# A change to a kernel

A Trainium2 kernel in Tile. Each change is traced through the code before it is run; then its result is given, and at the end why.

## The inputs

The reference program's inputs, by name, type and shape:

~~~text
x: float32 [4096, 512]
adj: int32 [4096, 4096]
L0_gnn_WQ: float32 [512, 512]
L0_gnn_WK: float32 [512, 512]
L0_gnn_WV: float32 [512, 512]
L0_gnn_we: float32 [1, 64]
L0_gnn_be: float32 [1]
L1_gnn_W_self: float32 [512, 512]
L1_gnn_b_self: float32 [512]
L1_gnn_W_nb: float32 [512, 512]
L1_gnn_b_nb: float32 [512]
L1_gnn_W_comb: float32 [1024, 512]
L1_gnn_b_comb: float32 [512]
~~~

## The kernel

This version passes the check below. Parts that the changes do not touch are left out, as marked.

~~~python
from contextlib import ExitStack
import concourse.bass as bass
import concourse.tile as tile
from concourse import mybir
from concourse.bass import ds, ts
from concourse.masks import make_identity
from concourse._compat import with_exitstack
F32 = mybir.dt.float32
BF16 = mybir.dt.bfloat16
I32 = mybir.dt.int32
AF = mybir.ActivationFunctionType
ALU = mybir.AluOpType
# ... lines 13 to 15 left out
P = 128
D = 512
# ... lines 18 to 25 left out
    st = pool.tile([P, n, 6], F32, tag="ln_st", name="ln_st")
# ... lines 27 to 69 left out
):
    nc = tc.nc
    N = x.shape[0]
    KT = N // P
# ... lines 74 to 82 left out
    dram = ctx.enter_context(tc.tile_pool(name="dram", bufs=1, space=DRAM))
# ... lines 84 to 94 left out
    with ExitStack() as l0:
# ... lines 96 to 99 left out
        with ExitStack() as pa:
# ... lines 101 to 113 left out
            for name, w in (("wq", wqT), ("wk", wkT), ("wv", wvT)):
                t = wp.tile([P, NC, D], F32, tag=name, name=name)
                nc.sync.dma_start(t, w.rearrange("(c p) f -> p c f", p=P))
                ws.append(t)
# ... lines 118 to 142 left out
                        pm = psm.tile([P, TB * P], F32, tag="pm", name="pm")
# ... lines 144 to 167 left out
                    pm = psm.tile([P, H, HD], F32, tag="pm", name="pv")
# ... lines 169 to 196 left out
        with ExitStack() as pb:
            bp = pb.enter_context(tc.tile_pool(name="b", bufs=2))
# ... lines 199 to 202 left out
            def load_tile(g, qt):
                qT = bp.tile([P, 2, P], F32, tag="qT", name="qT")
                nc.sync.dma_start(qT, qT_d[g, qt])
                xg = bp.tile([P, 2 * P], F32, tag="xg", name="xg")
                nc.sync.dma_start(xg, x[ts(qt, P), ts(g, 2 * P)])
# ... lines 208 to 214 left out
                return qT, xg, am
# ... lines 216 to 283 left out
            def values(u, k, hT):
# ... lines 285 to 297 left out
                if gi == NG - 1:
# ... lines 299 to 304 left out
                    if pr == 1 and s == 1:
                        xo = bp.tile([P, 2 * P], F32, tag="xo", name="xo")
                        nc.vector.scalar_tensor_tensor(
                            xo, u["o"], 1.0 / H, u["xg"], ALU.mult, ALU.add
                        )
                        nc.gpsimd.dma_start(x1_d[ts(qt, P), ts(g, 2 * P)], xo)
# ... lines 311 to 314 left out
            for ti in range(len(tiles) + 1):
                for pr in range(2):
                    u = None
                    if ti < len(tiles):
                        g, qt = tiles[ti]
                        if pr == 0:
                            qT, xg, am = loaded
# ... lines 322 to 324 left out
                        u = {
                            "at": (g, qt, pr), "qT": qT, "xg": xg, "am": am, "o": o,
# ... lines 327 to 364 left out
    with ExitStack() as l1:
# ... lines 366 to 372 left out
        with ExitStack() as pf:
# ... lines 374 to 380 left out
            with tc.tile_pool(name="foldtmp", bufs=1) as ft:
# ... lines 382 to 392 left out
                        pm = psm.tile([P, D], F32, tag="pm", name="pmw")
# ... lines 394 to 399 left out
                    pm = psm.tile([P, D], F32, tag="pm", name="pmb")
# ... lines 401 to 416 left out
                pg = psm.tile([P, D], F32, tag="pm", name="pg")
                pr_ = psm.tile([P, D], F32, tag="pm", name="pr")
# ... lines 419 to 425 left out
        with ExitStack() as pc:
            cp = pc.enter_context(tc.tile_pool(name="c", bufs=3))
# ... lines 428 to 465 left out
FIRST = 4
GMAX = 10
DENSE = 8
MAGIC = 0x5F3759DF
def stats_of(nc, pool, x, mv):
    st = pool.tile([P, 6], F32, tag="st_s", name="st_s")
# ... lines 472 to 483 left out
):
    nc = tc.nc
    N = x.shape[0]
    KT = N // P
    TB = 2
    NB = KT // TB
    dram = ctx.enter_context(tc.tile_pool(name="sdram", bufs=1, space=DRAM))
# ... lines 491 to 493 left out
    X1_d = dram.tile([N, 2, D], F32, tag="X1_d", name="X1_d")
    cp = ctx.enter_context(tc.tile_pool(name="sconst", bufs=1))
# ... lines 496 to 533 left out
        for at in (HALF_R - N, HALF_R - N // 2, END_R)
# ... lines 535 to 554 left out
    with ExitStack() as pa:
# ... lines 556 to 565 left out
        st = [dict() for _ in range(KT)]
# ... lines 567 to 570 left out
        def load_adj(t):
            halves = []
            for j in range(2):
# ... lines 574 to 579 left out
                halves.append(at)
# ... lines 581 to 654 left out
        def masks(t, j):
# ... lines 656 to 660 left out
            st[t].setdefault("mk", []).append(mk)
# ... lines 662 to 677 left out
        def stats(t):
# ... lines 679 to 721 left out
            pv = ps.tile([P, D], F32, tag="pm", name="pv")
# ... lines 723 to 726 left out
                vs = pool.tile([P, D], F32, tag="gs", name="vs")
# ... lines 728 to 814 left out
        for t in range(XB):
            stats(t)
# ... lines 817 to 819 left out
        for t in range(XB, 2 * XB - 1):
            stats(t)
# ... lines 822 to 826 left out
        for t in range(KT):
# ... lines 828 to 853 left out
            on(stats, t + 2 * XB - 1)
# ... lines 855 to 877 left out
        def more_values(n):
            for t in late_v[:n]:
                at = END_R + len(written) % 4 * D
                written.append(
# ... lines 882 to 900 left out
        pts = [psm.tile([P, HF], F32, tag="pm", name="r_pt") for k in range(2)]
# ... lines 902 to 904 left out
        pps = [psm.tile([P, HF], F32, tag="pm", name="r_pp") for k in range(2)]
# ... lines 906 to 947 left out
        pp = psm.tile([P, 2, KT], F32, tag="pm", name="r_pm")
# ... lines 949 to 960 left out
    with ExitStack() as pb:
        gp = pb.enter_context(tc.tile_pool(name="sg", bufs=4))
        bp = pb.enter_context(tc.tile_pool(name="sb", bufs=2))
        xp = pb.enter_context(tc.tile_pool(name="sbx", bufs=8))
        psq = pb.enter_context(tc.tile_pool(name="spsq", bufs=2, space=PSUM))
        pst = pb.enter_context(tc.tile_pool(name="spst2", bufs=2, space=PSUM))
        psm = pb.enter_context(tc.tile_pool(name="spsm2", bufs=3, space=PSUM))
        psk = pb.enter_context(tc.tile_pool(name="spsk", bufs=1, space=PSUM))
        pb.enter_context(tc.manual_schedule())
        def gather(dst, src, idx, at=0):
# ... lines 971 to 974 left out
            if at:
                beyond.append(last[0])
# ... lines 977 to 979 left out
        def put_rows(dst, r, src):
# ... lines 981 to 988 left out
            puts.append(new)
# ... lines 990 to 1000 left out
        st = [dict() for _ in range(KT)]
        def rows(r):
# ... lines 1003 to 1008 left out
            else:
                km = xp.tile([P, ROWX], F32, tag="km", name="km", bufs=8)
                gather(km, K_d[:, :], perm[:, r : r + 1], D)
            st[r].update(km=km, xg=km[:, M_X:ROWX])
        def query_norm(r):
# ... lines 1014 to 1017 left out
            nc.scalar.activation(
                s["hq"], s["xg"], AF.Relu, bias=smeta[:, r, M_LN + 1 - M_DEG : M_LN + 2 - M_DEG],
# ... lines 1020 to 1031 left out
        def key_gathers(r):
# ... lines 1033 to 1035 left out
            for g0 in range(1, S, GRP):
                g = min(GRP, S - g0)
                if r in fused:
# ... lines 1039 to 1041 left out
                    for i in range(g):
                        todo.append((kv[:, i, :], K_d[:, :], sidx[:, r, g0 + i : g0 + i + 1]))
                    tiles.append((kv[:, :, D:], g0, g))
                    continue
                kg = gp.tile([P, GRP, D], F32, tag="kg", name="kg")
                for i in range(g):
                    todo.append((kg[:, i, :], K_d[:, :], sidx[:, r, g0 + i : g0 + i + 1], D))
                tiles.append((kg[:, :g, :], g0, g))
            st[r]["kg"] = tiles
            return todo
        def value_gathers(r):
            s = st[r]
            s["o"] = xp.tile([P, D], F32, tag="o", name="o", bufs=3)
            return [(s["o"][:, ts(h, HD)], V_h, s["vi"][:, h : h + 1]) for h in range(H)]
        V_h = K_d.rearrange("n (a d) -> (n a) d", d=HD)
        def own_values(r):
            s = st[r]
            s["o"] = xp.tile([P, D], F32, tag="o", name="o", bufs=3)
            if r in wide:
                nc.scalar.copy(s["o"], s["own"][:, 0:D])
            else:
                gather(s["o"], K_d[:, :], perm[:, r : r + 1])
        def scores(r, within):
            s = st[r]
            sc = bp.tile([P, LIST, H], F32, tag="sc", name="sc", bufs=1)
            for kk, g0, g in s["kg"]:
                pr = bp.tile([P, GRP, D], F32, tag="pr", name="pr", bufs=1)
                nc.vector.tensor_tensor(
                    pr[:, :g, :], s["q"].unsqueeze(1).to_broadcast([P, g, D]), kk, ALU.mult
                )
                nc.vector.tensor_reduce(
                    sc[:, g0 : g0 + g, :],
                    pr[:, :g, :].rearrange("p g (h d) -> p g h d", h=H), AX.X, ALU.add,
                )
                if g0:
                    within()
                    within = lambda: None
            s["sc"] = sc
        def winners(r):
            s = st[r]
            S = CAPS[r]
            sc = s["sc"]
            idf = s["km"][:, D : D + LIST]
            pen = s["km"][:, D + M_PEN : D + M_PEN + LIST]
            nc.vector.tensor_tensor(
                sc[:, :S, :], sc[:, :S, :], pen[:, :S].unsqueeze(2).to_broadcast([P, S, H]),
                ALU.add,
            )
            m = bp.tile([P, H], F32, tag="m", name="m")
            nc.vector.tensor_reduce(
                m, sc[:, :S, :].rearrange("p s h -> p h s"), AX.X, ALU.max
            )
            mb = m.unsqueeze(1).to_broadcast([P, S, H])
            if r in fused:
                best = psk.tile([P, LISTV, H], F32, tag="best", name="best")[:, :S, :]
                nc.vector.scalar_tensor_tensor(
                    best, sc[:, :S, :], -TIE, mb, ALU.add, ALU.is_ge,
                    accum_out=cnts[:, r : r + 1],
                )
                for k in range(1, S):
                    nc.vector.copy_predicated(
                        s["o"].rearrange("p (h d) -> p h d", h=H),
                        best[:, k, :].bitcast(I32).unsqueeze(2).to_broadcast([P, H, HD]),
                        big[:, ds(others(r) + (k - 1) * 2 * D, D)].rearrange(
                            "p (h d) -> p h d", h=H
                        ),
                    )
                return
            nc.vector.scalar_tensor_tensor(
                sc[:, :S, :], sc[:, :S, :], -TIE, mb, ALU.add, ALU.is_ge,
                accum_out=cnts[:, r : r + 1],
            )
            nc.vector.tensor_tensor(
                sc[:, :S, :], sc[:, :S, :], idf[:, :S].unsqueeze(2).to_broadcast([P, S, H]),
                ALU.mult,
            )
            win = bp.tile([P, H], F32, tag="win", name="win")
            nc.vector.tensor_reduce(
                win, sc[:, :S, :].rearrange("p s h -> p h s"), AX.X, ALU.add
            )
            nc.vector.tensor_scalar(win, win, float(N - 1), float(VKX // HD), ALU.min, ALU.mult)
# ... lines 1123 to 1133 stand in the diff
                nc.scalar.activation(junk, xo, AF.Copy, scale=-1.0 / D, accum_out=q[:, 0:1])
                nc.scalar.activation(junk, xo, AF.Square, bias=q[:, 0:1], accum_out=q[:, 1:2])
                nc.scalar.activation(q[:, 2:3], q[:, 1:2], AF.Sqrt, bias=epsb, scale=1.0 / D)
                nc.scalar.activation(q[:, 3:4], q[:, 1:2], AF.Identity, bias=epsh, scale=-0.5 / D)
                s.update(xo=xo, sq=q, hn=junk)
                return
            mv = bp.tile([P, 2], F32, tag="mv1", name="mv1")
            stats_of(nc, bp, xo, mv)
            v = bp.tile([P, 1], F32, tag="v1", name="v1")
            nc.vector.tensor_scalar(v, mv[:, 1:2], EPS, None, ALU.add)
            rs = bp.tile([P, 1], F32, tag="rs1", name="rs1")
            nc.scalar.activation(rs, v, AF.Sqrt)
            s.update(xo=xo, mv=mv, v=v, rs=rs)
        def layer1_inverse(r):
            q = st[r]["sq"]
            nc.vector.reciprocal(q[:, 4:5], q[:, 2:3])
        def layer1_norm(r):
            s = st[r]
            if "sq" in s:
                xo, q = s["xo"], s["sq"]
                nc.scalar.activation(q[:, 5:6], q[:, 4:5], AF.Square)
                nc.scalar.activation(q[:, 5:6], q[:, 5:6], AF.Identity, bias=three, scale=q[:, 3:4])
                nc.scalar.activation(q[:, 6:7], q[:, 4:5], AF.Copy, scale=q[:, 5:6])
                nc.scalar.activation(q[:, 7:8], q[:, 6:7], AF.Copy, scale=q[:, 0:1])
                nc.scalar.activation(s["hn"], xo, AF.Relu, bias=q[:, 7:8], scale=q[:, 6:7])
                return
            xo, mv, v, rs = (s[k] for k in ("xo", "mv", "v", "rs"))
            nc.vector.reciprocal(rs, rs)
            newton(nc, bp, v, rs, 1, 1)
            nb = bp.tile([P, 1], F32, tag="nb1", name="nb1")
            nc.vector.scalar_tensor_tensor(nb, mv[:, 0:1], -1.0, rs, ALU.mult, ALU.mult)
            hn = bp.tile([P, D], F32, tag="hn1", name="hn1", bufs=3)
            nc.scalar.activation(hn, xo, AF.Relu, bias=nb, scale=rs)
            s["hn"] = hn
        def layer1_turn(r):
            st[r]["hnp"] = transposed(st[r]["hn"])
        def layer1_copy(r):
            s = st[r]
            s["hT1"] = bp.tile([P, NC, P], F32, tag="hT1", name="hT1")
            nc.scalar.copy(s["hT1"], s["hnp"])
        def layer1(r):
            s = st[r]
            s["pg"] = psm.tile([P, D], F32, tag="pm", name="pg")
            project(s["pg"], s["hT1"], wN)
            s["pr"] = own_product(s)
        def own_product(s):
            pr = psm.tile([P, D], F32, tag="pm", name="pr")
            nc.tensor.matmul(pr, ones[0:1, :], bb[0:1, :], start=True, stop=False)
            for c in range(NC):
                nc.tensor.matmul(pr, s["hT1"][:, c, :], wS[:, c, :], start=False, stop=(c == NC - 1))
            return pr
        def layer1_move(r):
            s = st[r]
            s["gs"] = bp.tile([P, D], F32, tag="gs", name="gs")
            nc.scalar.copy(s["gs"], s["pg"])
        def layer1_out(r):
            s = st[r]
            own = bp.tile([P, D], F32, tag="own", name="own")
            nc.vector.scalar_tensor_tensor(
                own, s["gs"], smeta[:, r, M_RD + 1 - M_DEG : M_RD + 2 - M_DEG], s["pr"],
                ALU.mult, ALU.add,
            )
            nc.sync.dma_start(X1_d[ts(r, P), 1, :], own)
        def scatter(r):
            put_rows(G_d[:, :], r, st[r]["gs"])
            st[r] = None
        def load_bias():
            for k in range(2):
                fb = bp.tile([P, D], F32, tag="own", name="fb")
                for c in range(NC):
                    nc.vector.tensor_copy(
                        fb[:, ts(c, P)], bcs[k][:, c : c + 1].to_broadcast([P, P])
                    )
                fbs.append(fb)
        fbs = []
        biased = []
        def fold(k, i):
            pm = psm.tile([P, D], F32, tag="pm", name="pmw")
            if i < NC:
                left = F[:, ds(2 * k * NC, NC), ts(i, P)]
            else:
                left = fbs[k].rearrange("p (c q) -> p c q", q=P)
            project(pm, left, F[:, ds((2 * k + 1) * NC, NC), :])
            if i < NC:
                nc.scalar.copy((wS, wN)[k][:, i, :], pm)
            else:
                biased.append(pm)
        def fold_bias():
            for pm in biased:
                nc.vector.tensor_tensor(bb, pm, bb, ALU.add)
        between = {
            1: [(1, i) for i in range(NC)], 2: [(0, i) for i in range(NC)],
            3: [(1, NC), (0, NC)],
        }
        def dense_words():
            wg = gp.tile([P, DENSE, SEG], F32, tag="kg", name="wg")
            for r in range(DENSE):
                gather(wg[:, r, :], W_d[:, :], perm[:, r : r + 1])
            return wg
        def dense_turn(wg):
            wT = wp.tile([P, 2, DENSE, P], I32, tag="w_a", name="wT")
            for a in range(0, DENSE, 2):
                pt = pst.tile([P, NC, P], F32, tag="tr", name="tr")
                for h in range(2):
                    for b in range(2):
                        nc.tensor.transpose(pt[:, 2 * h + b, :], wg[:, a + b, ts(h, P)], ident)
                nc.vector.tensor_copy(
                    wT[:, :, a : a + 2, :], pt.rearrange("p (h b) q -> p h b q", h=2)
                )
            return wT
        fused, apart = list(range(VTILE, KT)), list(range(VTILE))
        turns = apart[:FIRST]
        left, last_tiles, m = apart[FIRST:], fused[-3:], KT - FIRST - 3
        n = m - len(left)
        for k in range(m):
            f = (k + 1) * n // m
            turns.append(fused[f - 1] if f > k * n // m else left.pop(0))
        turns += last_tiles
        pos = {r: p for p, r in enumerate(turns)}
        OWN0 = (LISTV - 1) * 2 * D
        OWNS = (KT * D - OWN0) // VKX
        wide = [r for r in fused if r not in last_tiles and pos[r] > 7]
        big = room
        def others(r):
            return (CAPS[KT - 5] - 1) * 2 * D if r >= KT - 4 and r % 2 == 0 else 0
        plan = {k: {} for k in ("value", "stats", "turn", "layer1", "move")}
        ready, tail = [], []
        for r in turns:
            p = pos[r]
            if r in fused:
                ready.append((p + 1, p, r))
            else:
                v = p + 3 if p + 2 > FIRST and turns[p + 2] in apart else p + 2
                plan["value"][r] = v
                ready.append((v + 1, p, r))
        i = 0
        while ready:
            ripe = sorted(e for e in ready if e[0] <= i)
            for e in ripe[: 2 if i >= KT - 4 else 1]:
                ready.remove(e)
                r = e[2]
                plan["stats"][r] = i
                plan["turn"][r] = t = i if i >= KT - 2 else i + 1
                if t + 1 < KT - 1:
                    plan["layer1"][r] = t + 1
                    plan["move"][r] = t + 2
                else:
                    tail.append(r)
            i += 1
        def on(step, i):
            if 0 <= i < KT:
                return step(turns[i])
            return []
        def late(step, kind, i, *args):
            out_ = []
            for r in turns:
                if plan[kind].get(r) == i:
                    out_ += step(r, *args) or []
            return out_
        def tail_turn(r):
            k = tail.index(r)
            at = HALF_R + TAIL0 + k * D
            st[r]["hT1"] = room[:, at : at + D].rearrange("p (c q) -> p c q", q=P)
            nc.scalar.copy(st[r]["hT1"], st[r]["hnp"])
        def tail_product(r):
            s = st[r]
            s["pg"] = psm.tile([P, D], F32, tag="pm", name="pg")
            project(s["pg"], s["hT1"], wN)
        def tail_move(r):
            s = st[r]
            s["gs"] = gsl[tail.index(r) // GRP][:, tail.index(r) % GRP]
            nc.scalar.copy(s["gs"], s["pg"])
            put_rows(G_d[:, :], r, s["gs"])
        TAIL0 = KT * D // 2 - len(tail) * D
        for i in range(-5, KT):
            if i == -3:
                load_fold(0)
            if i == 0:
                load_bias()
            if i == 1:
                wS = wp.tile([P, NC, D], F32, tag="w_b", name="swS")
                wN = bp.tile([P, NC, D], F32, tag="swN", name="swN", bufs=1)
            a, b = on(key_gathers, i), late(value_gathers, "value", i)
            while a or b:
                for q, n in ((a, max(1, round(len(a) / max(1, len(b))))), (b, 1)):
                    for g in q[:n]:
                        gather(*g)
                    del q[:n]
            on(rows, i + 5)
            late(layer1_move, "move", i)
            on(query_copy, i + 2)
            late(layer1_copy, "layer1", i)
            early = [r for r in tail if plan["turn"][r] == i - 1]
            for r in early:
# ... lines 1328 to 1336 stand in the diff
                fold(*part)
            late(layer1, "layer1", i)
            for r in early:
                tail_product(r)
            if i in (-2, -1, 0):
                n = 2
                for t in late_v[:n]:
                    w = values_out(t, values(t, psm), bp, nc.sync)
                    for g in beyond:
                        tc.declare_no_dep(w.ins, g.ins, reason="other columns")
                    written.append(w)
                del late_v[:n]
# ... lines 1349 to 1356 stand in the diff
            late(scatter, "move", i)
            if i == KT - 2:
# ... lines 1359 to 1380 stand in the diff
            e = r
            while e < KT and CAPS[e] == CAPS[r]:
                e += 1
            nc.vector.tensor_scalar(
                over[:, r:e], smeta[:, r:e, 0], float(CAPS[r] - 1), 256.0, ALU.is_gt, ALU.mult
            )
            r = e
        nc.vector.tensor_scalar(cnts, cnts, float(H), 256.0, ALU.not_equal, ALU.mult)
        nc.vector.tensor_tensor(over, over, cnts, ALU.max)
        nc.vector.tensor_tensor(over, over, flags, ALU.max)
        fm = bp.tile([P, 1], F32, tag="fm", name="fm", bufs=1)
        nc.vector.tensor_reduce(fm, over, AX.X, ALU.max)
        nc.vector.tensor_scalar(fm, fm, 256.0, None, ALU.is_ge)
        fps = psk.tile([P, LISTV, H], F32, tag="best", name="fps")[0:1, 0, 0:1]
        nc.tensor.matmul(fps, fm, ones[:, 0:1], start=True, stop=True)
        fi = cp.tile([1, 1], I32, tag="fi", name="fi")
        nc.vector.tensor_copy(fi, fps)
        wT = dense_turn(wg)
        for r in tail:
            s = st[r]
            s["pr"] = own_product(s)
            layer1_out(r)
    with ExitStack() as pd:
        dp = pd.enter_context(tc.tile_pool(name="sd", bufs=4))
        gp = pd.enter_context(tc.tile_pool(name="sdg", bufs=3))
        psd = pd.enter_context(tc.tile_pool(name="spsd", bufs=1, space=PSUM))
        order = pd.enter_context(ExitStack())
        order.enter_context(tc.manual_schedule())
        dacc = [psd.tile([P, D], F32, tag=f"da{r}", name="da") for r in range(DENSE)]
        masks, keys = {}, {}
        def dense_mask(s):
            mk = gp.tile([P, 2, DENSE, P], F32, tag="mk", name="mk")
            nc.vector.tensor_scalar(
                mk.rearrange("p h b q -> p (h b q)").bitcast(I32),
                wT.rearrange("p h b q -> p (h b q)"), 22 - s, 0x40000000,
                ALU.logical_shift_left, ALU.bitwise_and,
            )
            masks[s] = mk
        def dense_keys(s):
            gk = gp.tile([P, 2, D], F32, tag="gk", name="gk")
            nc.scalar.dma_start(
                gk, G_d[ds(s * SEG, SEG), :].rearrange("(h p) f -> p h f", p=P)
            )
            keys[s] = gk
        def dense_sum(s):
            todo = [(h, r) for h in range(2) for r in range(DENSE)]
            if s == NPL - 1:
                todo.sort(key=lambda hr: hr[1])
            for h, r in todo:
                nc.tensor.matmul(
                    dacc[r], masks[s][:, h, r, :], keys[s][:, h, :],
                    start=(s == 0 and h == 0), stop=(s == NPL - 1 and h == 1),
                )
        def load_x1(r):
            x1 = dp.tile([P, 2, D], F32, tag="x1", name="x1", bufs=DENSE + 5)
            nc.sync.dma_start(x1, X1_d[ts(r, P), :, :])
            return x1
        def finish(r, acc, by, x1):
            x1, y = x1[:, 0, :], x1[:, 1, :]
            nc.vector.scalar_tensor_tensor(y, acc, by, y, ALU.mult, ALU.add)
            nc.vector.scalar_tensor_tensor(y, y, 0.0, x1, ALU.max, ALU.add)
            done.append((r, y))
        def put():
            put_rows(out[:, :], *done.pop(0))
        def total(g, n):
            acc = dp.tile([P, D], F32, tag="acc", name="acc", bufs=2)
            nc.vector.tensor_reduce(
                acc, g[:, 0:n, :].rearrange("p n f -> p f n"), AX.X, ALU.add
            )
            return acc
        def halved(g, n):
            while n > 1:
                h = n // 2
                nc.vector.tensor_tensor(
                    g[:, 0:h, :], g[:, 0:h, :], g[:, n - h : n, :], ALU.add
                )
                n -= h
            return g[:, 0, :]
        half = cp.tile([P, DENSE], F32, tag="half", name="half")
        nc.vector.tensor_scalar(half, smeta[:, 0:DENSE, M_RD - M_DEG], 0.5, None, ALU.mult)
        done = []
        puts.clear()
        for s in range(NPL):
            dense_keys(s)
        ahead = 3
        for s in range(ahead):
            dense_mask(s)
            dense_sum(s)
        s = ahead
        calls = 0
        pace = 11
# ... lines 1472 to 1478 stand in the diff
            for i in range(n):
# ... lines 1480 to 1485 stand in the diff
            while s < NPL and calls >= pace * (s - 2):
                dense_mask(s)
                dense_sum(s)
# ... lines 1489 to 1495 stand in the diff
    return nc.values_load(fi[0:1, 0:1], min_val=0, max_val=P)
def kernel_body(tc, *args):
    left = sparse_path(tc, *args)
    with tc.If(left > 0):
        general_path(tc, *args)
def program(arrays):
    import concourse.bacc as _bacc
    nc = _bacc.Bacc("TRN2", target_bir_lowering=False, num_devices=1)
    args = [
        nc.dram_tensor(n, a.shape, mybir.dt.from_np(a.dtype), kind="ExternalInput").ap()
        for n, a in arrays.items()
    ]
    args.append(
        nc.dram_tensor("out_dram", arrays["x_dram"].shape, F32, kind="ExternalOutput").ap()
    )
    with tile.TileContext(nc) as tc:
        kernel_body(tc, *args)
    return nc
def layout(inputs):
    import numpy as np
    names = [
        ("x", False), ("adj", False), ("L0_gnn_WQ", True), ("L0_gnn_WK", True),
        ("L0_gnn_WV", True), ("L0_gnn_we", False), ("L0_gnn_be", False),
        ("L1_gnn_W_self", True), ("L1_gnn_b_self", False), ("L1_gnn_W_nb", True),
        ("L1_gnn_b_nb", False), ("L1_gnn_W_comb", False), ("L1_gnn_b_comb", False),
    ]
    return {
        f"{n}_dram": np.ascontiguousarray(np.asarray(inputs[n]).T if t else np.asarray(inputs[n]))
        for n, t in names
    }
def kernel(**inputs):
    from concourse.bass_utils import run_bass_kernel_spmd as _run
    arrays = layout(inputs)
    r = _run(program(arrays), [arrays], core_ids=[0])
    return r.results[0]["out_dram"]
~~~

## The check

Each version is built for the chip and then run in the instruction-level simulator with its race detector on. The run must end, and the outputs must be finite and agree with the reference within bounds. A version can fail by a data race, a semaphore race, a deadlock, NaN or inf, wrong values, a read of memory that it has not written, or a refusal by the build. The simulator fills memory that was never written with NaN and refuses most reads of bytes that still belong to an earlier tile. Tile gives a tile its slot at its first write; tiles of one tag take their slots in the order in which the code first writes them, while other ready work may be reordered; a deadlock over slots is found when the kernel is built.

## Change 1, to the kernel above

~~~diff
--- before.py
+++ after.py
@@ -1123,11 +1123,16 @@
             vi = xp.tile([P, H], I32, tag="vi", name="vi")
             nc.vector.tensor_tensor(vi, win, hio, ALU.add)
             s["vi"] = vi
+        def layer1_xo(r):
+            s = st[r]
+            s["xo"] = xp.tile([P, D], F32, tag="xo", name="xo", bufs=2)
+            nc.vector.tensor_tensor(s["xo"], s["xg"], s["o"], ALU.add)
+            nc.sync.dma_start(X1_d[ts(r, P), 0, :], s["xo"])
         def layer1_stats(r, by_vector=False):
             s = st[r]
-            xo = xp.tile([P, D], F32, tag="xo", name="xo", bufs=2)
-            nc.vector.tensor_tensor(xo, s["xg"], s["o"], ALU.add)
-            nc.sync.dma_start(X1_d[ts(r, P), 0, :], xo)
+            if "xo" not in s:
+                layer1_xo(r)
+            xo = s["xo"]
             if not by_vector:
                 q = bp.tile([P, 8], F32, tag="q1", name="q1", bufs=3)
                 junk = bp.tile([P, D], F32, tag="hn1", name="hn1", bufs=3)
@@ -1328,9 +1333,7 @@
                 tail_turn(r)
             if i >= 0 and turns[i] in fused:
                 own_values(turns[i])
-            late(layer1_stats, "stats", i, i >= KT - 2)
-            if i >= KT - 2:
-                late(layer1_norm, "stats", i)
+            late(layer1_stats, "stats", i)
             on(query_norm, i + 4)
             on(query, i + 1)
             for part in between.get(i, ()):
@@ -1349,8 +1352,7 @@
             if i == max(between) + 1:
                 fold_bias()
             def within():
-                if i < KT - 2:
-                    late(layer1_inverse, "stats", i)
+                late(layer1_inverse, "stats", i)
                 late(layer1_out, "move", i)
             if i >= 0:
                 scores(turns[i], within)
@@ -1359,22 +1361,27 @@
                 wg = dense_words()
                 gsl = [gp.tile([P, GRP, D], F32, tag="kg", name="gs") for _ in range(2)]
             on(winners, i)
-            if i < KT - 2:
-                late(layer1_norm, "stats", i)
+            late(layer1_norm, "stats", i)
             on(query_turn, i + 3)
             late(layer1_turn, "turn", i)
             for r in early:
                 tail_move(r)
+        late(layer1_xo, "stats", KT)
+        for r in tail:
+            if plan["turn"][r] == KT - 1:
+                tail_turn(r)
+                tail_product(r)
         late(layer1_stats, "stats", KT, True)
         late(layer1_norm, "stats", KT)
         for r in tail:
-            if plan["turn"][r] < KT - 1:
-                continue
+            if plan["turn"][r] == KT - 1:
+                tail_move(r)
+        for r in tail:
             if plan["turn"][r] == KT:
                 layer1_turn(r)
-            tail_turn(r)
-            tail_product(r)
-            tail_move(r)
+                tail_turn(r)
+                tail_product(r)
+                tail_move(r)
         over = bp.tile([P, KT], F32, tag="over", name="over", bufs=1)
         r = 0
         while r < KT:
@@ -1472,7 +1479,7 @@
         x1s = {}
         for r in range(DENSE, KT):
             n = CAPS[r] - 1
-            for q in [*range(r, min(r + 4, KT)), *(range(DENSE) if r == KT - 1 else ())]:
+            for q in [*range(r, min(r + 4, KT)), *(range(DENSE) if r == KT - 2 else ())]:
                 if q not in x1s:
                     x1s[q] = load_x1(q)
             gg = room[:, ds(r % 3 * GMAX * D, GMAX * D)].rearrange("p (n f) -> p n f", f=D)
@@ -1480,6 +1487,10 @@
                 gather(gg[:, i, :], G_d[:, :], sidx[:, r, i + 1 : i + 2])
             if len(done) > 1:
                 put()
+            if r == KT - 1:
+                for k in range(DENSE // 2):
+                    finish(k, dacc[k], half[:, k : k + 1], x1s.pop(k))
+                    put()
             acc = (total if r < KT - 1 else halved)(gg, n)
             finish(r, acc, smeta[:, r, M_RD - M_DEG : M_RD + 1 - M_DEG], x1s.pop(r))
             calls += n + 1
@@ -1489,7 +1500,7 @@
                 s += 1
         while done:
             put()
-        for k in range(DENSE):
+        for k in range(DENSE // 2, DENSE):
             finish(k, dacc[k], half[:, k : k + 1], x1s.pop(k))
             put()
         order.close()
~~~

### Trace

1. Hunks in order.
 - 1123: `layer1_xo` is split out of `layer1_stats`; tag `xo` (2 slots), X1_d column 0, sync queue.
 - 1328: stats at i = KT-2 and KT-1 lose `by_vector`; the early norm goes; tags `q1`, `hn1` (3 each).
 - 1349: `within` always calls `layer1_inverse`.
 - 1359: norm always comes after `winners`. After the loop, `layer1_xo` for KT, then turn and product for turn == KT-1, then stats and norm for KT, then moves, then the KT row. PSUM tags `pm` (3) and `tr` (2), `room`, `gsl`.
 - 1472: the x1 loads of the DENSE rows move from r = KT-1 to r = KT-2; tag `x1`, DENSE+5 = 13 slots.
 - 1480: at r = KT-1, half the dense rows are finished and put, reading `dacc[0..3]`.
 - 1489: the last loop covers k = 4..7.

2. Name `xo`. `layer1_stats` runs `if "xo" not in s: layer1_xo(r)`, then `xo = s["xo"]`. `st[r]` gets no earlier "xo" in the printed lines. For KT rows `late(layer1_xo, "stats", KT)` writes it first, so stats does not allocate again. It reads `s["xg"]` and `s["o"]`. For the last fused turn, `copy_predicated` in `winners` at i = KT-1 wrote `o`, earlier on the Vector queue and tracked by Tile. Both inputs are SBUF and the output is SBUF, as before.

3. Does the scalar path at i = KT-2, KT-1 have everything before its reads? Stats writes q[:,0:4]. `layer1_inverse` reads q[:,2:3] and writes q[:,4:5]. `layer1_norm` reads q[:,4:5], q[:,3:4], q[:,0:1]. `within` is called inside `scores` at the first tile with g0 nonzero; `key_gathers` makes tiles from `range(1, S, GRP)`, so one exists whenever the cap is at least 2, as the gather counts `CAPS[r] - 1` suggest. Norm follows `on(winners, i)` and precedes `late(layer1_turn, "turn", i)`, which for i >= KT-2 takes the same row. Transposes therefore read a finished `hn`. KT rows use True, have no "sq", and take the vector branch with `mv`, `v`, `rs`.

4. Slots under `manual_schedule`: can `hn1` jam? Before, these rows wrote their `hn1` tile in the norm just after stats; now they write it as `junk` in stats. Both points lie before `layer1_turn` of iteration i and after the turns of i-1. The count of live tiles at first write is unchanged. `q1`: at most two rows per iteration (`ripe[: 2 if i >= KT - 4 else 1]`), each last read by norm in the same iteration; 2 of 3. `xo`: two rows, released by norm and the DMA before the next iteration's stats; 2 of 2. The KT `xo` comes after the norm of i = KT-1 in program order, so its wait points backwards.

5. Tail. The rows of turn == KT-1 are those with stats at KT-1, since stats at KT-2 gives t = KT-2; at most two. The new loop does at most two `tail_product`s before any `tail_move`: at most two `pm` tiles live. Is a third or fourth held? `layer1` is planned only for t+1 < KT-1, with move at t+2 <= KT-1, so those `pg` and `pr` are consumed by `layer1_move` and `layer1_out` inside the loop. Early tail rows are moved at the end of i = KT-1. So at most 2 of 3 slots. `tr`: the `hnp` tiles of these rows, at most two, are copied by `tail_turn` before `layer1_turn` of the KT row needs a slot. Each row of turn KT-1 gets turn, product and move; each of KT gets all four; earlier ones were done as `early`. None is lost or doubled.

6. The copy into `room` at `HALF_R + TAIL0 + k*D` now precedes the KT stats. Addresses are unchanged. The previous readers of `room`, such as `copy_predicated` from `big` in `winners`, are earlier in the code, so Tile orders write after read. The KT stats read `xo`, already formed apart from `room`. `gsl` indices still go by `tail.index(r)`, so the moves hit distinct blocks.

7. x1 slots. `done` holds two rows at the top of each late trip: r = 8 leaves 1, r = 9 leaves 2, r = 10 puts one and finishes one. At r = KT-2, before the put, KT-4 and KT-3 are in `done`, KT-2 and KT-1 in `x1s`: 4, plus 8 new loads = 12 of 13. The load that takes an old slot waits on a put already in program order. At r = KT-1, `range(31, 32)` (with KT = 32) finds its row loaded. X1_d rows 0..7 were written in the phase before, tracked through the DRAM tile.

8. FIFO at r = KT-1: `done` = [KT-3, KT-2]; one put leaves [KT-2]. Four finish/put pairs put KT-2, 0, 1, 2 and leave [3]. `finish(KT-1)` gives [3, KT-1]; `while done` drains both; k = 4..7 follow. Every row is put once, and each y lives until its put. The gathers of KT-1 are issued on GpSimd before these puts, so none waits behind them.

9. Are `dacc[0..3]` complete when read? The only printed issue after `ahead = 3` is `while s < NPL and calls >= pace * (s - 2)` at the end of each trip. `room` holds three gather areas of 10*D, and the `22 - s` shift bounds NPL; KT = 32 and SEG = 256 would give NPL = 16. Then s = 15 needs calls >= 11*13 = 143, formerly by the end of r = 31, now by the end of r = 30: 23 rows averaging 6.2 calls. CAPS is in left-out lines. With GMAX = 10 a cap may be 11 at r = 8, falling towards the end; the last row is among the smallest. The old total had to reach 143 with 24 rows, so the new one fails only if the surplus is smaller than the last cap. Should it fail, the read would come before the sum is complete. The printed lines do not show that.

10. Given completion, a PSUM conflict? Each `da{r}` is [P, 512] fp32 = 2 KiB, one bank. The Trainium skill's PSUM page says two engines on one bank and quadrant collide; reads of da0..3 depend on those banks' matmuls, while the remaining sums of da4..7 lie elsewhere. The last plane is sorted by r, so banks 0..3 end first. The Vector op has one PSUM tensor input, `acc`; `y` is SBUF and `half` is written before the loop. The limit of one PSUM tensor input is kept.

11. Weighing. Slots, names and orders close by the lines above. The riskiest new access is `finish(k, dacc[k], ...)` at r = KT-1; it is covered if the pacing `while` has issued plane NPL-1 by then, which the caps make likely but do not show. The second riskiest, the at most two live `pm` tiles, closes by `bufs=3`. The forecast is a pass, with a sum not complete at that read as the remaining risk.

Verdict before the run: it passes the check (chance of passing: 77 in 100).

### Result

The version passed the check. It also gave the right result on a Trainium2 chip.

## Why change 1 passed

A near version deadlocked:

~~~text
DeadlockException: Deadlock detected!
Tile pr_6926 (needed by I-6927, InstMatmult from kernel.py::1186) is waiting for a slot of tag 'pm' of pool 'spsm2' (bufs=3); all of that tag's slots are held by pg_6921, pr_6817, pr_6915.
Tile gs_7017 (needed by I-7018, InstTensorCopy from kernel.py::1193) is waiting for a slot of tag 'gs' (without tag= or offset=, a tile's tag is its name) of pool 'sb' (bufs=2); all of that tag's slots are held by gs_6886, gs_7015.
If the tiles on a line above must be live at the same time, raise bufs= for their tag or give some of them another tag.
  line 1549, in kernel: r = _run(program(arrays), [arrays], core_ids=[0])
[cut]
~~~

From that version to this one:

~~~diff
--- before.py
+++ after.py
@@ -1200,8 +1200,7 @@
             )
             nc.sync.dma_start(X1_d[ts(r, P), 1, :], own)
-        def scatter(r, kept=False):
+        def scatter(r):
             put_rows(G_d[:, :], r, st[r]["gs"])
-            if not kept:
-                st[r] = None
+            st[r] = None
         def load_bias():
             for k in range(2):
@@ -1312,5 +1311,4 @@
             put_rows(G_d[:, :], r, s["gs"])
         TAIL0 = KT * D // 2 - len(tail) * D
-        outs = []
         for i in range(-5, KT):
             if i == -3:
@@ -1356,17 +1354,12 @@
             def within():
                 late(layer1_inverse, "stats", i)
-                if i < KT - 2:
-                    late(layer1_out, "move", i)
+                late(layer1_out, "move", i)
             if i >= 0:
                 scores(turns[i], within)
-            late(scatter, "move", i, i >= KT - 2)
+            late(scatter, "move", i)
             if i == KT - 2:
                 wg = dense_words()
                 gsl = [gp.tile([P, GRP, D], F32, tag="kg", name="gs") for _ in range(2)]
             on(winners, i)
-            if i >= KT - 2:
-                for r in turns:
-                    if plan["move"].get(r) == i:
-                        outs.append(r)
             late(layer1_norm, "stats", i)
             on(query_turn, i + 3)
@@ -1390,6 +1383,4 @@
                 tail_product(r)
                 tail_move(r)
-        for r in outs:
-            layer1_out(r)
         over = bp.tile([P, KT], F32, tag="over", name="over", bufs=1)
         r = 0
~~~

The easiest place to break was the three `pm` slots and two `gs` slots near the end of the loop. `layer1` takes a `pg` and a `pr` per row. `layer1_move` releases `pg`, but `pr` stays held until `layer1_out` reads it, and `gs` until both `layer1_out` and the write that `scatter` issues have read it. Here `within` runs `late(layer1_out, "move", i)` in every iteration that calls `scores`.

The near version skipped that for `i >= KT - 2` and ran `layer1_out` only after the tail. Its message shows the result: `pr_6926` finds `pm` held by `pg_6921`, `pr_6817` and `pr_6915`, while `gs_7017` finds `gs` held by `gs_6886` and `gs_7015`. Likely `gs_7017` is the copy that would free `pg_6921`, and `pr_6817` with `gs_6886` belongs to the row moved at KT-2. The postponed outputs stand on Vector behind `layer1_inverse` of KT-1, whose Scalar statistics are issued after the blocked `layer1_move`. That is a cycle.

With the output in `within` at KT-2, one `pr` and one `gs` come free before KT-1's moves, and Scalar reaches those moves without needing later TensorE work. The rule, slots held until the last reader, comes from the message and the code.

The trace in hindsight. Step 5 decided it: `pg` and `pr` are "consumed by `layer1_move` and `layer1_out` inside the loop". It then counted only the tail loop, 2 of 3. It did not count two rows in one `late(layer1, "layer1", i)`, which `ripe[: 2 if i >= KT - 4 else 1]` allows and which ask for four `pm` tiles beside a carried `pr`, and it did not examine `gs`; step 11 credits `bufs=3` alone.

Step 3 is false in "for i >= KT-2 takes the same row": at KT-2, `layer1_turn` also takes rows with stats at KT-3, since `t = i if i >= KT - 2 else i + 1`.

Step 9 rested on left-out lines (CAPS, NPL). The pass settles that the sums are complete before `finish(k, dacc[k], ...)` for the tested build.

To carry over. When a consumer such as `layer1_out` moves across loop iterations under a manual schedule, count every tile its reads keep alive, in each tag, against `bufs`, and check whether the consumer stands behind work that waits for those same slots.
